# A change to a kernel

A Trainium2 kernel in Tile for eight cores. Each change is traced through the code before it is run; then its result is given, and at the end why.

## The inputs

From the reference program:

~~~python
kernel_name = 'mk_conv_attn_hybrid_d2_conv_nhwc768_r4_b21587'
~~~

The reference program's inputs, by name, type and shape, before any split over the cores:

~~~text
x: bfloat16 [16, 16, 16, 192]
L0_conv_W1: bfloat16 [48, 192]
L0_conv_b1: bfloat16 [48]
L0_conv_W2: bfloat16 [192, 48]
L0_conv_b2: bfloat16 [192]
L1_attn_Wq: bfloat16 [192, 192]
L1_attn_bq: bfloat16 [192]
L1_attn_Wk: bfloat16 [192, 16]
L1_attn_bk: bfloat16 [16]
L1_attn_Wv: bfloat16 [192, 16]
L1_attn_bv: bfloat16 [16]
L1_ffn_gate_w: bfloat16 [8, 192]
L1_ffn_gate_bank: bfloat16 [8, 192, 384]
L1_ffn_up_bank: bfloat16 [8, 192, 384]
L1_ffn_down_bank: bfloat16 [8, 384, 192]
~~~

## The kernel

This version passes the check below.

~~~python
import ml_dtypes
import numpy as np
import concourse.bass as bass
from concourse import mybir
from concourse.libnrt import PhysicalAddress, get_dma_mask_from_physical, logical_to_physical_core_id
F32 = mybir.dt.float32
BF16 = mybir.dt.bfloat16
F16 = mybir.dt.float16
ACT = mybir.ActivationFunctionType
ALU = mybir.AluOpType
AX = mybir.AxisListType
def input_shard_spec():
    return {"x": (("core_a", "core_b", "hbm"), None, None, None)}
def _lowpass():
    n, line = 16, 4
    k = np.arange(n)
    f = np.exp(-2j * np.pi * np.outer(k, k) / n)
    keep = np.zeros(n)
    keep[n // 2 - line:n // 2 + line] = 1.0
    keep = np.fft.ifftshift(keep)
    a = np.conj(f) @ np.diag(keep) @ f / n
    return np.real(np.kron(a, a))
def _consts():
    p = _lowpass()
    order = np.arange(256).reshape(128, 2)
    pt = np.zeros((128, 2, 2, 128), np.float32)
    for j in range(2):
        for jo in range(2):
            pt[:, j, jo, :] = p[np.ix_(order[:, jo], order[:, j])].T
    return np.eye(128, dtype=np.float32).astype(ml_dtypes.bfloat16), pt.reshape(128, 512).astype(np.float16)
def kernel(tc, ins, outs):
    nc = tc.nc
    out = outs[0][:, :, :, :]
    x = ins["x"][:, :, :, :].rearrange("i h w c -> i (h w) c")
    c1_np, c2_np = _consts()
    c1_d = nc.inline_tensor(c1_np, "c_first")
    c2_d = nc.inline_tensor(c2_np, "c_second")
    PE, DVE, ACTE = mybir.EngineType.PE, mybir.EngineType.DVE, mybir.EngineType.Activation
    with (
        tc.sbuf_pool(name="cst", bufs=1) as cst,
        tc.sbuf_pool(name="wrk", bufs=2) as wrk,
        tc.sbuf_pool(name="hid", bufs=4) as hid,
        tc.psum_pool(name="ps", bufs=8) as ps,
    ):
        xt = [cst.tile([128, 416], BF16, name=f"xt{i}") for i in range(2)]
        c1 = cst.tile([128, 128], BF16, name="c1")
        pm = cst.tile([128, 2, 256], F16, name="pm")
        w1g = cst.tile([128, 256], BF16, name="w1g")
        gwn = cst.tile([128, 256], BF16, name="gwn")
        b1r = cst.tile([128, 48], BF16, name="b1r")
        w1t = cst.tile([128, 2, 48], BF16, name="w1t")
        gwt = cst.tile([128, 2, 8], BF16, name="gwt")
        w2n = cst.tile([128, 2, 128], BF16, name="w2n")
        bvb = cst.tile([128, 16], BF16, name="bvb")
        ext = cst.tile([128, 3, 192], BF16, name="ext")
        wvx = cst.tile([128, 3, 16], BF16, name="wvx")
        wa = [cst.tile([128, 8, 384], BF16, name=f"w_{n}_a") for n in ("g", "u")]
        wt = cst.tile([128, 8, 384], BF16, name="w_tail")
        wd = cst.tile([128, 8, 3, 192], BF16, name="w_d")
        g = [cst.tile([128, 2, 128], BF16, name=f"g{i}") for i in range(2)]
        inv = [cst.tile([128, 256], BF16, name=f"inv{i}") for i in range(2)]
        xn = [cst.tile([128, 2, 256], F16, name=f"xn{i}") for i in range(2)]
        scr = cst.tile([128, 2], F32, name="scr")
        pos = cst.tile([128, 128], BF16, name="pos")
        neg = cst.tile([128, 128], BF16, name="neg")
        half = cst.tile([128, 2], F32, name="half")
        idh = cst.tile([128, 128], F16, name="idh")
        csn = cst.tile([128, 16], F32, name="csn")
        ident = c1[:]
        zed = cst.tile([128, 512], BF16, name="zed")
        with tc.manual_schedule(engines={PE, DVE, ACTE, mybir.EngineType.Pool, mybir.EngineType.SP}):
            nc.vector.memset(zed[:], 0.0)
            nc.vector.memset(wvx[:], 0.0)
            nc.vector.memset(w2n[:], 0.0)
            nc.vector.memset(b1r[:], 0.0)
            nc.vector.memset(w1g[:], 0.0)
            nc.vector.memset(scr[:], 0.0)
            nc.vector.memset(gwn[:], 0.0)
            nc.sync.dma_start(out=xt[0][:, 0:384], in_=x[0].rearrange("(p j) c -> p (j c)", j=2))
            nc.scalar.dma_start(out=c1[:], in_=c1_d[:, :])
            nc.sync.dma_start(out=w1g[0:48, 0:192], in_=ins["L0_conv_W1"][:, :])
            nc.scalar.dma_start(out=b1r[0:1, :], in_=ins["L0_conv_b1"][:].unsqueeze(0))
            nc.scalar.dma_start(out=pm[:], in_=c2_d[:, :].rearrange("p (j t) -> p j t", j=2))
            nc.scalar.activation(scr[:, 1:2], scr[:, 0:1], ACT.Gelu)
            nc.gpsimd.dma_start(out=wvx[0:96, 0:2, :], in_=ins["L1_attn_Wv"][:, :].rearrange("(k p) d -> p k d", k=2))
            nc.sync.dma_start(out=w2n[0:96, :, 0:48], in_=ins["L0_conv_W2"][:, :].rearrange("(k p) d -> p k d", k=2))
            nc.gpsimd.dma_start(out=w2n[0:96, :, 64:65], in_=ins["L0_conv_b2"][:].rearrange("(k p) -> p k", k=2).unsqueeze(2))
            nc.sync.dma_start(out=xt[1][:, 0:384], in_=x[1].rearrange("(p j) c -> p (j c)", j=2))
            nc.gpsimd.dma_start(out=gwn[0:8, 0:192], in_=ins["L1_ffn_gate_w"][:, :])
            nc.gpsimd.dma_start(out=bvb[:], in_=ins["L1_attn_bv"][:].partition_broadcast(128))
            gb, ub, db = (ins[f"L1_ffn_{n}_bank"][:, :, :] for n in ("gate", "up", "down"))
            for e0, e1 in ((0, 1), (1, 2), (2, 4), (4, 6), (6, 8)):
                for k, bank in enumerate((gb, ub)):
                    nc.sync.dma_start(out=wa[k][:, e0:e1, :], in_=bank[e0:e1, 0:128, :].rearrange("e c h -> c e h"))
                    nc.sync.dma_start(out=wt[64 * k:64 * k + 64, e0:e1, :], in_=bank[e0:e1, 128:192, :].rearrange("e c h -> c e h"))
                nc.sync.dma_start(out=wd[:, e0:e1], in_=db[e0:e1].rearrange("e (p b) c -> p e b c", b=3))
            nc.vector.memset(pos[:], 1.0)
            nc.vector.memset(w1t[:], 0.0)
            nc.vector.memset(ext[:, 0:2, :], 0.0)
            for i in range(2):
                nc.vector.memset(xt[i][:, 384:416], 0.0)
            nc.vector.memset(g[0][:], 0.0)
            nc.vector.memset(inv[0][:], 0.0)
            nc.vector.memset(inv[0][64:65, :], 1.0)
            nc.vector.memset(half[:], -0.5)
            nc.vector.memset(neg[:], -1.0)
            nc.gpsimd.memset(g[1][:], 0.0)
            nc.gpsimd.memset(inv[1][:], 0.0)
            nc.gpsimd.memset(inv[1][64:65, :], 1.0)
        def bank_(dt=F32, cols=512):
            return ps.tile([128, cols], dt, name="bk", tag="bk")
        def aux_(dt=F32, cols=512):
            return bank_(dt, cols)
        def warm(n, cols=512):
            pz = aux_()
            for _ in range(n):
                nc.tensor.matmul(pz[:, 0:cols], lhsT=zed[:, 0:128], rhs=zed[:, 0:cols], start=True, stop=True, skip_group_check=True)
        xtt = [cst.tile([128, 2, 256], BF16, name=f"xtt{i}") for i in range(2)]
        t1 = [cst.tile([128, 2, 192], F32, name=f"t1_{i}") for i in range(2)]
        xnt = [cst.tile([128, 2, 256], F16, name=f"xnt{i}") for i in range(2)]
        wgt = [cst.tile([128, 2, 8], F32, name=f"wgt{i}") for i in range(2)]
        def prep_a():
            pw = bank_(BF16, 1024)
            for k in range(2):
                nc.tensor.transpose(pw[:, k * 128:(k + 1) * 128], w1g[:, k * 96:k * 96 + 128], ident)
            nc.vector.tensor_copy(w1t[0:96, :, :], pw[0:96, 0:256].rearrange("p (k m) -> p k m", k=2)[:, :, 0:48])
        def prep_b():
            for k in range(2):
                nc.vector.tensor_copy(ext[0:96, k, k * 96:(k + 1) * 96], c1[0:96, 0:96])
            nc.vector.tensor_copy(idh[:], ident)
        def prep_c():
            pw = bank_(BF16, 1024)
            for k in range(2):
                nc.tensor.transpose(pw[:, k * 128:(k + 1) * 128], w2n[:, k, :], ident)
            nc.vector.tensor_copy(ext[:, 2, :].rearrange("p (k c) -> p k c", k=2), pw[:, 0:256].rearrange("p (k c) -> p k c", k=2)[:, :, 0:96])
            pr = bank_()
            for k in range(2):
                nc.tensor.matmul(pr[:, 0:16], lhsT=w2n[:, k, :], rhs=wvx[:, k, :], start=(k == 0), stop=(k == 1), skip_group_check=True)
            for k in range(2):
                nc.tensor.matmul(pr[:, 16:32], lhsT=neg[:], rhs=wvx[:, k, :], start=False, stop=(k == 1), skip_group_check=True)
            nc.vector.tensor_copy(wvx[:, 2, :], pr[:, 0:16])
            nc.vector.tensor_copy(csn[:], pr[:, 16:32])
        def prep_d():
            pw = aux_(BF16, 1024)
            for k in range(2):
                nc.tensor.transpose(pw[:, k * 128:(k + 1) * 128], gwn[:, k * 128:(k + 1) * 128], ident)
            nc.vector.tensor_copy(gwt[:], pw[:, 0:256].rearrange("p (k m) -> p k m", k=2)[:, :, 0:8])
        def front(i):
            for k in range(2):
                px = bank_(BF16, 1024)
                for j in range(2):
                    c0 = j * 192 + k * 96
                    nc.tensor.transpose(px[:, j * 128:(j + 1) * 128], xt[i][:, c0:c0 + 128], ident)
                if i == 0 and k == 0:
                    nc.vector.tensor_copy(xtt[i][:, k, :], px[:, 0:256])
                else:
                    nc.scalar.activation(xtt[i][:, k, :], px[:, 0:256], ACT.Copy)
            yield "xtt"
            pg = bank_()
            for j in range(2):
                for k in range(2):
                    nc.tensor.matmul(pg[:, j * 48:(j + 1) * 48], lhsT=xtt[i][:, k, j * 128:(j + 1) * 128], rhs=w1t[:, k, :], start=(j == 0 and k == 0), stop=False, skip_group_check=True)
                nc.tensor.matmul(pg[:, j * 48:(j + 1) * 48], lhsT=pos[:], rhs=b1r[:], start=False, stop=True, skip_group_check=True)
            nc.scalar.activation(g[i][:, :, 0:48], pg[:, 0:96].rearrange("p (j d) -> p j d", j=2), ACT.Gelu)
            yield "gelu"
            pt = ps.tile([128, 2, 208], F32, name="pt", tag="bk")
            for j in range(2):
                for k in range(2):
                    nc.tensor.matmul(pt[:, j, 0:192], lhsT=xtt[i][:, k, j * 128:(j + 1) * 128], rhs=ext[:, k, :], start=(j == 0 and k == 0), stop=False, skip_group_check=True)
            yield "tx"
            pv = bank_()
            for j in range(2):
                nc.tensor.matmul(pv[:, 0:256], lhsT=g[i][:, j, :], rhs=pm[:, j, :], start=(j == 0), stop=(j == 1))
            nc.scalar.activation(inv[i][0:48, :], pv[0:48, 0:256], ACT.Abs)
            yield "inv"
            for j in range(2):
                for k in range(2):
                    nc.tensor.matmul(pt[:, j, 192:208], lhsT=xtt[i][:, k, j * 128:(j + 1) * 128], rhs=wvx[:, k, :], start=False, stop=False, skip_group_check=True)
            for j in range(2):
                iv = inv[i][:, j * 128:(j + 1) * 128]
                nc.tensor.matmul(pt[:, j, 0:192], lhsT=iv, rhs=ext[:, 2, :], start=False, stop=True, skip_group_check=True)
                nc.tensor.matmul(pt[:, j, 192:208], lhsT=iv, rhs=wvx[:, 2, :], start=False, stop=True, skip_group_check=True)
            yield "t"
            mv = [wrk.tile([128, 2, 2], F32, name=f"mv{k}") for k in range(2)]
            rs = [wrk.tile([128, 2], F32, name=f"rs{k}") for k in range(2)]
            vc = wrk.tile([128, 2, 16], F32, name="vc")
            vs = wrk.tile([128, 2, 16], F32, name="vs")
            def stats(k, j, src, eps=True):
                st = wrk.tile([128, 6], F32, name=f"st{k}{j}")
                nc.vector.bn_stats(st[:], src)
                nc.vector.bn_aggr(mv[k][:, j, :], st[:])
                if eps:
                    nc.vector.tensor_scalar(rs[k][:, j:j + 1], mv[k][:, j, 1:2], 1e-5, None, op0=ALU.add)
                    nc.gpsimd.tensor_tensor(rs[k][:, j:j + 1], rs[k][:, j:j + 1], half[:, 0:1], op=ALU.pow)
            def heads(ap):
                return ap.rearrange("p (n d) -> p n d", d=16)
            def vsum(j):
                nc.vector.scalar_tensor_tensor(vs[:, j, :], in0=vc[:, j, :], scalar=rs[0][:, j:j + 1], in1=bvb[:], op0=ALU.mult, op1=ALU.add)
            def resid(j):
                nc.vector.tensor_add(heads(t1[i][:, j, :]), heads(pt[:, j, 0:192]), vs[:, j, :].unsqueeze(1).broadcast_to([128, 12, 16]))
            def norm(j):
                o = nc.vector.tensor_scalar(xn[i][:, j, 0:192], t1[i][:, j, :], mv[1][:, j, 0:1], rs[1][:, j:j + 1], op0=ALU.subtract, op1=ALU.mult)
                nc.vector.tensor_copy(xn[i][:, j, 192:256], xn[i][:, j, 128:192])
                return o
            if i == 0:
                for j in range(2):
                    stats(0, j, pt[:, j, 0:192])
                for j in range(2):
                    nc.vector.scalar_tensor_tensor(vc[:, j, :], in0=csn[:], scalar=mv[0][:, j, 0:1], in1=pt[:, j, 192:208], op0=ALU.mult, op1=ALU.add)
                yield "ln0"
                vsum(0)
                resid(0)
                st = [wrk.tile([128, 6], F32, name=f"sl{j}") for j in range(2)]
                nc.vector.bn_stats(st[0][:], t1[i][:, 0, :])
                vsum(1)
                nc.vector.bn_aggr(mv[1][:, 0, :], st[0][:])
                resid(1)
                nc.vector.tensor_scalar(rs[1][:, 0:1], mv[1][:, 0, 1:2], 1e-5, None, op0=ALU.add)
                nc.gpsimd.tensor_tensor(rs[1][:, 0:1], rs[1][:, 0:1], half[:, 0:1], op=ALU.pow)
                stats(1, 1, t1[i][:, 1, :])
                for j in range(2):
                    last = norm(j)
            else:
                ts = cst.tile([128, 2, 208], F32, name="ts")
                nc.scalar.activation(ts[:], pt[:], ACT.Copy)
                yield "ts"
                b2 = [128, 2, 16]
                for j in range(2):
                    stats(0, j, ts[:, j, 0:192], eps=False)
                nc.gpsimd.tensor_scalar(rs[0][:], mv[0][:, :, 1], 1e-5, None, op0=ALU.add)
                nc.gpsimd.tensor_tensor(rs[0][:], rs[0][:], half[:], op=ALU.pow)
                nc.gpsimd.tensor_mul(vc[:], csn[:].unsqueeze(1).broadcast_to(b2), mv[0][:, :, 0:1].broadcast_to(b2))
                nc.gpsimd.tensor_add(vc[:], vc[:], ts[:, :, 192:208])
                nc.gpsimd.tensor_mul(vs[:], vc[:], rs[0][:].unsqueeze(2).broadcast_to(b2))
                nc.gpsimd.tensor_add(vs[:], vs[:], bvb[:].unsqueeze(1).broadcast_to(b2))
                for j in range(2):
                    nc.gpsimd.tensor_add(heads(t1[i][:, j, :]), heads(ts[:, j, 0:192]), vs[:, j, :].unsqueeze(1).broadcast_to([128, 12, 16]))
                yield "ln1"
                for j in range(2):
                    stats(1, j, t1[i][:, j, :], eps=False)
                nc.gpsimd.tensor_scalar(rs[1][:], mv[1][:, :, 1], 1e-5, None, op0=ALU.add)
                nc.gpsimd.tensor_tensor(rs[1][:], rs[1][:], half[:], op=ALU.pow)
                yield "ln2"
                for j in range(2):
                    last = norm(j)
            px = [bank_(F16, 1024) if i == 0 else aux_(F16, 1024) for k in range(2)]
            yield last
            for j in range(2):
                for k in range(2):
                    nc.tensor.transpose(px[k][:, j * 128:(j + 1) * 128], xn[i][:, j, k * 128:(k + 1) * 128], idh[:])
                if i == 0 and j == 0:
                    warm(1)
            if i == 0:
                nc.vector.tensor_copy(xnt[i][:, 0, :], px[0][:, 0:256])
            else:
                nc.scalar.activation(xnt[i][:, 0, :], px[0][:, 0:256], ACT.Copy)
            nc.scalar.activation(xnt[i][:, 1, :], px[1][:, 0:256], ACT.Copy)
            yield "xn"
            pl = aux_()
            for j in range(2):
                for k in range(2):
                    nc.tensor.matmul(pl[:, j * 8:(j + 1) * 8], lhsT=xnt[i][:, k, j * 128:(j + 1) * 128], rhs=gwt[:, k, :], start=(j == 0 and k == 0), stop=(k == 1), skip_group_check=True)
            yield "logits"
            lg = wrk.tile([128, 2, 8], F32, name="lg")
            nc.vector.tensor_copy(lg[:], pl[:, 0:16].rearrange("p (j e) -> p j e", j=2))
            b8 = [128, 2, 8]
            mx = wrk.tile(b8, F32, name="mx")
            for j in range(2):
                nc.vector.max(mx[:, j, :], lg[:, j, :])
            d = wrk.tile(b8, F32, name="d")
            nc.vector.tensor_sub(d[:], mx[:, :, 0:1].broadcast_to(b8), lg[:])
            th = wrk.tile(b8, F32, name="th")
            nc.scalar.activation(th[:], d[:], ACT.Tanh, scale=0.5)
            me = wrk.tile(b8, F32, name="me")
            nc.vector.tensor_tensor(me[:], lg[:], mx[:, :, 1:2].broadcast_to(b8), op=ALU.is_ge)
            nc.vector.tensor_scalar(th[:], th[:], 1.0, None, op0=ALU.add)
            ee = wrk.tile(b8, F32, name="ee")
            nc.vector.reciprocal(ee[:], th[:])
            nc.vector.tensor_scalar(ee[:], ee[:], 2.0, -1.0, op0=ALU.mult, op1=ALU.add)
            s12 = wrk.tile([128, 2], F32, name="s12")
            zz = wrk.tile([128, 2], F32, name="zz")
            nc.vector.tensor_mul(me[:], me[:], ee[:])
            nc.vector.reduce_sum(zz[:], ee[:], axis=AX.X)
            nc.vector.reduce_sum(s12[:], me[:], axis=AX.X)
            nc.vector.scalar_tensor_tensor(s12[:], in0=zz[:], scalar=1e-8, in1=s12[:], op0=ALU.mult, op1=ALU.add)
            nc.vector.reciprocal(s12[:], s12[:])
            nc.vector.tensor_mul(wgt[i][:], me[:], s12[:].unsqueeze(2).broadcast_to(b8))
            yield "router"
        every = cst.tile([128, 8, 2, 2, 192], BF16, name="every")
        t2 = [cst.tile([128, 2, 192], BF16, name=f"t2_{i}") for i in range(2)]
        def gate_up(i, e0, **hooks):
            blocks = [(e0 + q, b) for q in range(2) for b in range(3)]
            pa = [bank_() for _ in range(6)]
            for n, (e, b) in enumerate(blocks):
                m, sl = n // 2, slice((n % 2) * 256, (n % 2) * 256 + 256)
                for k in range(2):
                    r = slice(64 * k, 64 * k + 64)
                    nc.tensor.matmul(pa[2 * m + k][:, sl], lhsT=wt[r, e, b::3], rhs=xnt[i][r, 1, :], start=(n % 2 == 0), stop=False, skip_group_check=True)
            hooks.get("tails", list)()
            hs = []
            for m in range(3):
                for k in range(2):
                    for n in (2 * m, 2 * m + 1):
                        e, b = blocks[n]
                        nc.tensor.matmul(pa[2 * m + k][:, (n % 2) * 256:(n % 2) * 256 + 256], lhsT=wa[k][:, e, b::3], rhs=xnt[i][:, 0, :], start=False, stop=True, skip_group_check=True)
                s = hid.tile([128, 512], BF16, name="s")
                nc.scalar.activation(s[:], pa[2 * m][:], ACT.Silu)
                h = hid.tile([128, 2, 256], BF16, name="h", bufs=7)
                nc.vector.tensor_mul(h[:].rearrange("p b t -> p (b t)"), pa[2 * m + 1][:], s[:])
                hs += [h[:, 0, :], h[:, 1, :]]
                hooks.get(f"m{m}", list)()
            return hs
        def down(i, e, hs):
            y = ps.tile([128, 2, 192], F32, name="y", tag="bk")
            for b in range(3):
                for j in range(2):
                    nc.tensor.matmul(y[:, j, :], lhsT=hs[b][:, j * 128:(j + 1) * 128], rhs=wd[:, e, b, :], start=(b == 0 and j == 0), stop=(b == 2), skip_group_check=True)
            if i == 1 and e % 2 == 0:
                for j in range(2):
                    nc.vector.scalar_tensor_tensor(t1[i][:, j, :], in0=y[:, j, :], scalar=wgt[i][:, j, e:e + 1], in1=t1[i][:, j, :], op0=ALU.mult, op1=ALU.add)
            else:
                yw = hid.tile([128, 2, 192], F32, name="yw")
                for j in range(2):
                    nc.scalar.activation(yw[:, j, :], y[:, j, :], ACT.Copy, scale=wgt[i][:, j, e:e + 1])
                dst = t2[i] if e == 7 else t1[i]
                (nc.gpsimd if i == 0 else nc.vector).tensor_add(dst[:], yw[:], t1[i][:])
        def down_last(i, e0, hs):
            for q in range(2):
                for j in range(2):
                    e = e0 + q
                    y = bank_()
                    for b in range(3):
                        nc.tensor.matmul(y[:, 0:192], lhsT=hs[3 * q + b][:, j * 128:(j + 1) * 128], rhs=wd[:, e, b, :], start=(b == 0), stop=(b == 2))
                    dst = t2[i] if q else t1[i]
                    nc.vector.scalar_tensor_tensor(dst[:, j, :], in0=y[:, 0:192], scalar=wgt[i][:, j, e:e + 1], in1=t1[i][:, j, :], op0=ALU.mult, op1=ALU.add)
        fr = [front(0), front(1)]
        def go(i, upto):
            for s in fr[i]:
                if s == upto or (upto == "xl" and not isinstance(s, str)):
                    return s
        with tc.manual_schedule(engines={PE, ACTE, DVE, mybir.EngineType.Pool}):
            warm(6)
            prep_b()
            go(0, "xtt")
            prep_a()
            warm(1)
            go(0, "gelu")
            go(0, "tx")
            go(0, "inv")
            prep_c()
            go(0, "t")
            prep_d()
            go(0, "ln0")
            go(1, "xtt")
            go(1, "gelu")
            nc.scalar.activation(scr[:, 1:2], g[1][:, 0, 0:1], ACT.Silu)
            go(1, "tx")
            go(1, "inv")
            warm(6)
            go(0, "xl")
            go(0, "xn")
            go(1, "t")
            go(1, "ts")
            go(1, "ln1")
            pairs = [(i, e) for i in range(2) for e in range(0, 8, 2)]
            prev = None
            for n, (i, e) in enumerate(pairs):
                if prev:
                    (pi, pe), ph = prev
                if n + 1 == len(pairs):
                    hs = gate_up(i, e, tails=lambda: down(pi, pe, ph[0:3]), m1=lambda: down(pi, pe + 1, ph[3:6]))
                    prev = (i, e), hs
                    break
                hs = gate_up(i, e, **({"tails": lambda: go(n // 4, "logits")} if n in (0, 4) else {}))
                if prev:
                    down(pi, pe, ph[0:3])
                    if n == 3:
                        go(1, "xn")
                    down(pi, pe + 1, ph[3:6])
                if n in (0, 4):
                    go(n // 4, "router")
                if n == 1:
                    go(1, "ln2")
                if n == 2:
                    go(1, "xl")
                prev = (i, e), hs
            down_last(*prev[0], prev[1])
        out_v = out.rearrange("(r i) h w c -> i r (h w) c", i=2).rearrange("i r (p j) c -> i p r j c", j=2)
        with tc.collective(replica_groups=[list(range(8))], shared_outs=[every[:]], sems=2) as cc:
            for i in range(2):
                for arm in tc.SwitchCoreId([mybir.EngineType.Pool], n=128):
                    rank = arm.logical % 8
                    root = logical_to_physical_core_id(arm.logical - rank)
                    mask = get_dma_mask_from_physical(arm.pa.phys, root)
                    pa = PhysicalAddress.from_phys(root)
                    if rank:
                        cc.remote_dma(every[:, rank, i].rearrange("p j c -> p (j c)"), t2[i][:].rearrange("p j c -> p (j c)"), remote_sem=cc.sems[i], dma_engine_mask=mask, pid=pa.pnc, routing_id=pa.rid)
                    else:
                        if i == 0:
                            cc.wait_entry_barrier(synchronizes=[every[:]])
                        total = 0
                        for r in range(1, 8):
                            total += bin(get_dma_mask_from_physical(logical_to_physical_core_id(arm.logical + r), root)).count("1")
                        cc.wait_inc(cc.sems[i], total, acquire=[every[:, 1:8, i]])
                for arm in tc.SwitchCoreId([mybir.EngineType.SP], n=128):
                    if arm.logical % 8 == 0:
                        nc.sync.dma_start(out=out_v[i, :, 0], in_=t2[i][:])
                        for r0, r1 in ((1, 5), (5, 8)):
                            nc.sync.dma_start(out=out_v[i, :, r0:r1], in_=every[:, r0:r1, i])
~~~

## The check

Each version is built for the chip and then run in the instruction-level simulator with its race detector on. The run must end, and the outputs must be finite and agree with the reference within bounds. A version can fail by a data race, a semaphore race, a deadlock, NaN or inf, wrong values, a read of memory that it has not written, or a refusal by the build. The simulator fills memory that was never written with NaN and refuses most reads of bytes that still belong to an earlier tile. Tile gives a tile its slot at its first write; tiles of one tag take their slots in the order in which the code first writes them, while other ready work may be reordered; a deadlock over slots is found when the kernel is built.

## Change 1, to the kernel above

~~~diff
--- before.py
+++ after.py
@@ -65,15 +65,16 @@
         neg = cst.tile([128, 128], BF16, name="neg")
         half = cst.tile([128, 2], F32, name="half")
         idh = cst.tile([128, 128], F16, name="idh")
+        eps = cst.tile([128, 1], F32, name="eps")
         csn = cst.tile([128, 16], F32, name="csn")
         ident = c1[:]
         zed = cst.tile([128, 512], BF16, name="zed")
         with tc.manual_schedule(engines={PE, DVE, ACTE, mybir.EngineType.Pool, mybir.EngineType.SP}):
+            nc.vector.memset(w1g[:], 0.0)
+            nc.vector.memset(b1r[:], 0.0)
+            nc.vector.memset(wvx[:], 0.0)
             nc.vector.memset(zed[:], 0.0)
-            nc.vector.memset(wvx[:], 0.0)
             nc.vector.memset(w2n[:], 0.0)
-            nc.vector.memset(b1r[:], 0.0)
-            nc.vector.memset(w1g[:], 0.0)
             nc.vector.memset(scr[:], 0.0)
             nc.vector.memset(gwn[:], 0.0)
             nc.sync.dma_start(out=xt[0][:, 0:384], in_=x[0].rearrange("(p j) c -> p (j c)", j=2))
@@ -104,6 +105,7 @@
             nc.vector.memset(inv[0][64:65, :], 1.0)
             nc.vector.memset(half[:], -0.5)
             nc.vector.memset(neg[:], -1.0)
+            nc.vector.memset(eps[:], 1e-5)
             nc.gpsimd.memset(g[1][:], 0.0)
             nc.gpsimd.memset(inv[1][:], 0.0)
             nc.gpsimd.memset(inv[1][64:65, :], 1.0)
@@ -161,25 +163,32 @@
                 for k in range(2):
                     nc.tensor.matmul(pg[:, j * 48:(j + 1) * 48], lhsT=xtt[i][:, k, j * 128:(j + 1) * 128], rhs=w1t[:, k, :], start=(j == 0 and k == 0), stop=False, skip_group_check=True)
                 nc.tensor.matmul(pg[:, j * 48:(j + 1) * 48], lhsT=pos[:], rhs=b1r[:], start=False, stop=True, skip_group_check=True)
+            pt = [ps.tile([128, 208], F32, name="pt", tag="bk") for _ in range(2)]
+            def vraw():
+                for j in range(2):
+                    for k in range(2):
+                        nc.tensor.matmul(pt[j][:, 192:208], lhsT=xtt[i][:, k, j * 128:(j + 1) * 128], rhs=wvx[:, k, :], start=False, stop=False, skip_group_check=True)
+            for j in range(2):
+                for k in range(2):
+                    nc.tensor.matmul(pt[j][:, 0:192], lhsT=xtt[i][:, k, j * 128:(j + 1) * 128], rhs=ext[:, k, :], start=(k == 0), stop=False, skip_group_check=True)
+            if i == 1:
+                vraw()
+            yield "tx"
             nc.scalar.activation(g[i][:, :, 0:48], pg[:, 0:96].rearrange("p (j d) -> p j d", j=2), ACT.Gelu)
             yield "gelu"
-            pt = ps.tile([128, 2, 208], F32, name="pt", tag="bk")
-            for j in range(2):
-                for k in range(2):
-                    nc.tensor.matmul(pt[:, j, 0:192], lhsT=xtt[i][:, k, j * 128:(j + 1) * 128], rhs=ext[:, k, :], start=(j == 0 and k == 0), stop=False, skip_group_check=True)
-            yield "tx"
             pv = bank_()
             for j in range(2):
                 nc.tensor.matmul(pv[:, 0:256], lhsT=g[i][:, j, :], rhs=pm[:, j, :], start=(j == 0), stop=(j == 1))
+            yield "inv_mm"
             nc.scalar.activation(inv[i][0:48, :], pv[0:48, 0:256], ACT.Abs)
             yield "inv"
-            for j in range(2):
-                for k in range(2):
-                    nc.tensor.matmul(pt[:, j, 192:208], lhsT=xtt[i][:, k, j * 128:(j + 1) * 128], rhs=wvx[:, k, :], start=False, stop=False, skip_group_check=True)
+            if i == 0:
+                vraw()
+            yield "tv"
             for j in range(2):
                 iv = inv[i][:, j * 128:(j + 1) * 128]
-                nc.tensor.matmul(pt[:, j, 0:192], lhsT=iv, rhs=ext[:, 2, :], start=False, stop=True, skip_group_check=True)
-                nc.tensor.matmul(pt[:, j, 192:208], lhsT=iv, rhs=wvx[:, 2, :], start=False, stop=True, skip_group_check=True)
+                nc.tensor.matmul(pt[j][:, 0:192], lhsT=iv, rhs=ext[:, 2, :], start=False, stop=True, skip_group_check=True)
+                nc.tensor.matmul(pt[j][:, 192:208], lhsT=iv, rhs=wvx[:, 2, :], start=False, stop=True, skip_group_check=True)
             yield "t"
             mv = [wrk.tile([128, 2, 2], F32, name=f"mv{k}") for k in range(2)]
             rs = [wrk.tile([128, 2], F32, name=f"rs{k}") for k in range(2)]
@@ -197,32 +206,39 @@
             def vsum(j):
                 nc.vector.scalar_tensor_tensor(vs[:, j, :], in0=vc[:, j, :], scalar=rs[0][:, j:j + 1], in1=bvb[:], op0=ALU.mult, op1=ALU.add)
             def resid(j):
-                nc.vector.tensor_add(heads(t1[i][:, j, :]), heads(pt[:, j, 0:192]), vs[:, j, :].unsqueeze(1).broadcast_to([128, 12, 16]))
+                nc.vector.tensor_add(heads(t1[i][:, j, :]), heads(pt[j][:, 0:192]), vs[:, j, :].unsqueeze(1).broadcast_to([128, 12, 16]))
             def norm(j):
                 o = nc.vector.tensor_scalar(xn[i][:, j, 0:192], t1[i][:, j, :], mv[1][:, j, 0:1], rs[1][:, j:j + 1], op0=ALU.subtract, op1=ALU.mult)
                 nc.vector.tensor_copy(xn[i][:, j, 192:256], xn[i][:, j, 128:192])
                 return o
+            def rstd(k):
+                nc.scalar.activation(rs[k][:], mv[k][:, :, 1], ACT.Sqrt, bias=eps[:])
+            def stats2(k, src):
+                st = [wrk.tile([128, 6], F32, name=f"st{k}{j}") for j in range(2)]
+                for j in range(2):
+                    nc.vector.bn_stats(st[j][:], src(j))
+                for j in range(2):
+                    nc.vector.bn_aggr(mv[k][:, j, :], st[j][:])
             if i == 0:
-                for j in range(2):
-                    stats(0, j, pt[:, j, 0:192])
-                for j in range(2):
-                    nc.vector.scalar_tensor_tensor(vc[:, j, :], in0=csn[:], scalar=mv[0][:, j, 0:1], in1=pt[:, j, 192:208], op0=ALU.mult, op1=ALU.add)
-                yield "ln0"
-                vsum(0)
-                resid(0)
-                st = [wrk.tile([128, 6], F32, name=f"sl{j}") for j in range(2)]
-                nc.vector.bn_stats(st[0][:], t1[i][:, 0, :])
-                vsum(1)
-                nc.vector.bn_aggr(mv[1][:, 0, :], st[0][:])
-                resid(1)
-                nc.vector.tensor_scalar(rs[1][:, 0:1], mv[1][:, 0, 1:2], 1e-5, None, op0=ALU.add)
-                nc.gpsimd.tensor_tensor(rs[1][:, 0:1], rs[1][:, 0:1], half[:, 0:1], op=ALU.pow)
-                stats(1, 1, t1[i][:, 1, :])
-                for j in range(2):
-                    last = norm(j)
+                stats2(0, lambda j: pt[j][:, 0:192])
+                rstd(0)
+                for j in range(2):
+                    nc.vector.scalar_tensor_tensor(vc[:, j, :], in0=csn[:], scalar=mv[0][:, j, 0:1], in1=pt[j][:, 192:208], op0=ALU.mult, op1=ALU.add)
+                nc.vector.reciprocal(rs[0][:], rs[0][:])
+                for j in range(2):
+                    vsum(j)
+                for j in range(2):
+                    resid(j)
+                stats2(1, lambda j: t1[i][:, j, :])
+                rstd(1)
+                nc.vector.reciprocal(rs[1][:], rs[1][:])
+                for j in range(2):
+                    last = nc.vector.tensor_scalar(xn[i][:, j, 0:192], t1[i][:, j, :], mv[1][:, j, 0:1], rs[1][:, j:j + 1], op0=ALU.subtract, op1=ALU.mult)
+                nc.vector.tensor_copy(xn[i][:, :, 192:256], xn[i][:, :, 128:192])
             else:
                 ts = cst.tile([128, 2, 208], F32, name="ts")
-                nc.scalar.activation(ts[:], pt[:], ACT.Copy)
+                for j in range(2):
+                    nc.scalar.activation(ts[:, j, :], pt[j][:], ACT.Copy)
                 yield "ts"
                 b2 = [128, 2, 16]
                 for j in range(2):
@@ -245,16 +261,14 @@
                     last = norm(j)
             px = [bank_(F16, 1024) if i == 0 else aux_(F16, 1024) for k in range(2)]
             yield last
-            for j in range(2):
-                for k in range(2):
+            for k in range(2) if i == 0 else (1, 0):
+                for j in range(2):
                     nc.tensor.transpose(px[k][:, j * 128:(j + 1) * 128], xn[i][:, j, k * 128:(k + 1) * 128], idh[:])
-                if i == 0 and j == 0:
-                    warm(1)
-            if i == 0:
-                nc.vector.tensor_copy(xnt[i][:, 0, :], px[0][:, 0:256])
-            else:
-                nc.scalar.activation(xnt[i][:, 0, :], px[0][:, 0:256], ACT.Copy)
-            nc.scalar.activation(xnt[i][:, 1, :], px[1][:, 0:256], ACT.Copy)
+            for k in (1, 0):
+                if i == 0:
+                    nc.vector.tensor_copy(xnt[i][:, k, :], px[k][:, 0:256])
+                else:
+                    nc.scalar.activation(xnt[i][:, k, :], px[k][:, 0:256], ACT.Copy)
             yield "xn"
             pl = aux_()
             for j in range(2):
@@ -310,12 +324,12 @@
                 hs += [h[:, 0, :], h[:, 1, :]]
                 hooks.get(f"m{m}", list)()
             return hs
-        def down(i, e, hs):
+        def down(i, e, hs, dve=False):
             y = ps.tile([128, 2, 192], F32, name="y", tag="bk")
             for b in range(3):
                 for j in range(2):
                     nc.tensor.matmul(y[:, j, :], lhsT=hs[b][:, j * 128:(j + 1) * 128], rhs=wd[:, e, b, :], start=(b == 0 and j == 0), stop=(b == 2), skip_group_check=True)
-            if i == 1 and e % 2 == 0:
+            if dve or i == 1 and e % 2 == 0:
                 for j in range(2):
                     nc.vector.scalar_tensor_tensor(t1[i][:, j, :], in0=y[:, j, :], scalar=wgt[i][:, j, e:e + 1], in1=t1[i][:, j, :], op0=ALU.mult, op1=ALU.add)
             else:
@@ -339,39 +353,45 @@
                 if s == upto or (upto == "xl" and not isinstance(s, str)):
                     return s
         with tc.manual_schedule(engines={PE, ACTE, DVE, mybir.EngineType.Pool}):
-            warm(6)
+            warm(5)
             prep_b()
             go(0, "xtt")
             prep_a()
             warm(1)
             go(0, "gelu")
-            go(0, "tx")
             go(0, "inv")
+            nc.scalar.activation(scr[:, 1:2], inv[0][:, 0:1], ACT.Sqrt)
             prep_c()
+            go(0, "tv")
             go(0, "t")
             prep_d()
-            go(0, "ln0")
             go(1, "xtt")
+            go(1, "tx")
+            warm(9)
+            go(0, "xl")
             go(1, "gelu")
             nc.scalar.activation(scr[:, 1:2], g[1][:, 0, 0:1], ACT.Silu)
-            go(1, "tx")
-            go(1, "inv")
-            warm(6)
-            go(0, "xl")
             go(0, "xn")
-            go(1, "t")
-            go(1, "ts")
-            go(1, "ln1")
+            def early():
+                go(0, "logits")
+                go(1, "inv_mm")
             pairs = [(i, e) for i in range(2) for e in range(0, 8, 2)]
             prev = None
             for n, (i, e) in enumerate(pairs):
                 if prev:
                     (pi, pe), ph = prev
                 if n + 1 == len(pairs):
-                    hs = gate_up(i, e, tails=lambda: down(pi, pe, ph[0:3]), m1=lambda: down(pi, pe + 1, ph[3:6]))
+                    def pre():
+                        down(pi, pe, ph[0:3], dve=True)
+                        down(pi, pe + 1, ph[3:6], dve=True)
+                    hs = gate_up(i, e, tails=pre)
                     prev = (i, e), hs
                     break
-                hs = gate_up(i, e, **({"tails": lambda: go(n // 4, "logits")} if n in (0, 4) else {}))
+                hs = gate_up(i, e, **({"tails": early} if n == 0 else {"tails": lambda: go(1, "logits")} if n == 4 else {}))
+                if n == 0:
+                    go(1, "inv")
+                    go(1, "t")
+                    go(1, "ts")
                 if prev:
                     down(pi, pe, ph[0:3])
                     if n == 3:
@@ -379,6 +399,8 @@
                     down(pi, pe + 1, ph[3:6])
                 if n in (0, 4):
                     go(n // 4, "router")
+                if n == 0:
+                    go(1, "ln1")
                 if n == 1:
                     go(1, "ln2")
                 if n == 2:
~~~

### Trace

**Step 1. The diff, hunk by hunk.**
- Constants: new `eps` [128,1] F32. Five memsets are reordered, and `memset(eps[:], 1e-5)` is added.
- `front`: `pt` changes from one [128,2,208] tile to two [128,208] tiles, still tag "bk". `vraw()` is split out, and runs before "tx" for i = 1 and after "inv" for i = 0. The Gelu moves after "tx". New stops "inv_mm" and "tv" appear.
- Statistics for i = 0: ScalarE `Sqrt` with bias `eps` plus a VectorE reciprocal replace the Pool `pow`. `stats2` is new. The i = 1 `ts` copy becomes two copies.
- Transposes: the k/j loop order changes, the inner `warm(1)` goes, and the evacuation engines change.
- `down` gains `dve`.
- Driver: warm counts and order change. `early` runs logits of 0 and "inv_mm" of 1 inside the first `gate_up`. "inv", "t", "ts" and "ln1" of 1 move behind it. The last pair uses `pre`.

**Step 2. Constants.** `eps` is 4 bytes per partition, written by VectorE before the first `rstd`. As a [128,1] F32 pointer bias it is a legal ScalarE operand. The memset reorder touches distinct tiles, and each memset still precedes the DMA into its tile. Nothing is lost here.

**Step 3. Does accumulation in the split `pt` still work?** For each j the first matmul is `pt[j][:, 0:192]` with `start=(k == 0)`. It clears the written bits of the bank over all four quadrants. k = 1 adds.

`vraw` then writes columns 192:208 with `start=False`: k = 0 finds clear bits and overwrites, k = 1 adds. The `iv` matmuls add last. The Trainium skill's PSUM page gives this idiom: start only on the first matmul in the bank, disjoint columns after. For i = 1 `vraw` reads `wvx[:, 0:2]`, filled by a memset and a DMA, while `prep_c` writes `wvx[:, 2]`; prep_c is also called earlier. The values are right.

**Step 4. The new statistics.** `mv[k][:, :, 1]` is [128,2] with step 2, and `rs[k]` is [128,2]. The result is sqrt(var + 1e-5), then its reciprocal, which equals the former power of -0.5 up to table error. `vsum` reads `rs[0]` after the reciprocal on the same engine, with waits generated by the framework. `vc` reads `mv[0]` and one PSUM tensor, `pt[j][:, 192:208]`; the other operands are in SBUF, so one PSUM tensor input is respected. The preload `Sqrt` of `inv[0][:, 0:1]` reads zeros, absolute values and a one: no NaN. Correct.

**Step 5. Transposes and `xnt`.** Both px tiles are written in full over columns 0:256 before either copy, in either loop order. `xn[:, :, 192:256]` is filled by the merged copy before the transposes. `xnt` gets both k halves. Closed by `for k in (1, 0):`.

**Step 6. How many "bk" slots are live before the first `gate_up`?** The pool has `bufs=8`, and a PSUM tile is padded to a bank, so 8 slots fill all 8 banks.

Calls: `go(1, "xtt")` writes two px, which are evacuated. `go(1, "tx")` writes pg(1), then pt0(1) and pt1(1). Together with pt0(0) and pt1(0) that makes 5. `warm(9)` makes 6, and that tile has no reader. px(0) twice makes 8 at most, with the warm tile free once its matmuls end. This fits.

`go(1, "gelu")` frees pg(1). `go(0, "xl")` has read pt(0), freeing two. `go(0, "xn")` frees px(0). Left at entry to `gate_up(0, 0)`: pt0(1) and pt1(1), which is 2 slots. Their last readers are the two `ts` copies, called only after `gate_up` returns.

**Step 7. Does `gate_up(0, 0, tails=early)` fit?** The tail loop runs six blocks: n = 0 has m = 0, writing pa[0] and pa[1]; n = 1 the same banks at columns 256:512; n = 2 writes pa[2], pa[3]; n = 5 has m = 2, writing pa[4], pa[5]. All six are first written before the hook. Live: 2 + 6 = 8 of 8.

Then `hooks.get("tails", list)()` runs `early`. `go(0, "logits")` first writes `pl = aux_()`, a ninth tile. `go(1, "inv_mm")` would write `pv`, a tenth.

**Step 8. Can any of the eight be released first?**
- pa[0] and pa[1] are released after the Silu and the multiply of m = 0. Those need the `wa` matmuls with `stop=True`, which come after the hook on TensorE.
- pt0(1) and pt1(1) are released after the `ts` copies. Those need the `iv` matmuls, which need `inv[1]`, which needs `pv`, which stands behind `pl`.

So `pl` waits for a slot whose release depends on TensorE work issued behind `pl`.

**Step 9. Could TensorE run the `wa` matmuls before `pl`?** They depend only on `xnt[0]`, `wa` and the pa banks, so a free scheduler could pull them up, and the first-write order would still hold. The region, however, is `with tc.manual_schedule(engines={PE, ACTE, DVE, mybir.EngineType.Pool})`, and PE is named in it; read literally, written order is kept on those engines. The definition of `manual_schedule` is not printed, so this is the one soft spot.

The version before agrees with that reading: it called `go(1, "ts")` before the loop, leaving 6 + `pl` = 7 in the same place.

**Step 10. The remaining places.** At n = 4, six pa and `pl` make 7, since pt(1) and px(1) are gone by then. In the last pair, `pre` writes two y tiles beside six pa: 8, which fits, and each y is freed by VectorE operations that need nothing further from TensorE. `down` with `dve=True` for e = 4 and 5 updates `t1[1]`, as before. `down_last` still writes `t2[1]` for e = 7. The collective is untouched.

**Step 11. Forecast.** The arithmetic, the flags and the new operands hold. The slot count does not: splitting `pt` and postponing the `ts` copies leaves two banks held through the first `gate_up`, whose six accumulators fill the rest before `pl` and `pv` ask for two more. With TensorE kept in written order this is a cycle on every schedule, met when the kernel is built. The expected result is a deadlock over PSUM slots.

Verdict before the run: it deadlocks (chance of passing: 15 in 100).

### Result

The version deadlocked.

~~~text
concourse.bass_interp.DeadlockException: Deadlock detected!
Tile bk_370 (needed by I-371, InstMatmult from kernel.py::276) is waiting for a slot of tag 'bk' (without tag= or offset=, a tile's tag is its name) of pool 'ps' (bufs=8); all of that tag's slots are held by bk_352, bk_353, bk_354, bk_355, bk_356, bk_357, pt_291, pt_292.
If the tiles on a line above must be live at the same time, raise bufs= for their tag or give some of them another tag.
Core 0, ins I-372, InstMatmult from kernel.py::276 deadlocked waiting for instruction I-371, InstMatmult from kernel.py::276 to start in instruction I-372
Core 0, ins I-373, InstMatmult from kernel.py::276 deadlocked waiting for instruction I-372, InstMatmult from kernel.py::276 to start in instruction I-373
Core 0, ins I-376, InstMatmult from kernel.py::181 deadlocked waiting for instruction I-371, InstMatmult from kernel.py::276 to start in instruction I-376
Core 0, ins I-376, InstMatmult from kernel.py::181 deadlocked waiting for instruction I-374, InstMatmult from kernel.py::276 to start in instruction I-376
Core 0, ins I-377, InstMatmult from kernel.py::181 deadlocked waiting for instruction I-376, InstMatmult from kernel.py::181 to start in instruction I-377
Core 0, ins I-378, InstMatmult from kernel.py::319 deadlocked waiting for instruction I-377, InstMatmult from kernel.py::181 to start in instruction I-378
Core 0, ins I-379, InstMatmult from kernel.py::319 deadlocked waiting for instruction I-378, InstMatmult from kernels/tile_own_9
~~~

## Trying a fix

Steps 6 to 9 found it. The message's waiting bk_370 is `pl`; bk_352 to bk_357 are the six `pa`, and pt_291 and pt_292 the two unread `pt[j]` of front(1). The repair can give `early` releases issued ahead of it; `m0` has two.

~~~diff
--- before.py
+++ after.py
@@ -388,5 +388,5 @@
                     prev = (i, e), hs
                     break
-                hs = gate_up(i, e, **({"tails": early} if n == 0 else {"tails": lambda: go(1, "logits")} if n == 4 else {}))
+                hs = gate_up(i, e, **({"m0": early} if n == 0 else {"tails": lambda: go(1, "logits")} if n == 4 else {}))
                 if n == 0:
                     go(1, "inv")
~~~

At hook `m0` the Silu and the multiply that last read pa[0] and pa[1] are already issued and need no later TensorE work. `pl` and `pv` take those two slots, so the count stays at 8. The `ts` copies then free both pt tiles before the second pair. The risk is a hidden fault in the new statistics or in a later slot count; n = 4 needs 7 slots and the last pair 8, so it looks small. Chance of passing: 88 in 100.

The patched version passed the check.

The pass confirms that `early` finds its two slots at hook `m0`, and that the hazard its forecast feared in the statistics and the later counts fails no check; the patched version was not run on a chip. The patch cures the fault for the check. It keeps the split `pt` and the late `ts` copies, and gives up only the place of the logits and of the `inv_mm` matmuls before the first `wa` matmuls. Hook `m1` should serve too, untested.

## Why change 1 failed

The rule is in the message and the code: `bufs=8` gives tag `bk` eight slots, TensorE keeps its written order under `manual_schedule`, and a hook may first write a tile only if some slot is free or is released by work that does not stand behind the hook on that engine. Before the change, `go(1, "ts")` ran ahead of the loop, so no `pt` tile was live in the first `gate_up`, and the `tails` hook there asked for `pl` alone.

On a chip. The build stops while the instructions are being ordered, so no program exists and nothing reaches a chip.

The trace in hindsight. The forecast was right. Steps 7 and 8 decided it. Step 9 rested on the unprinted definition of `manual_schedule`; the result supports its reading, since I-378 waits behind I-377 and I-376 waits for I-374, so TensorE kept its written order. Step 9's count of 7 for the kernel before the change holds, as does step 10's count of 8 for the last pair, an arrangement that the patched version keeps. Step 7's second request, `pv`, would also have lacked a slot; in the patched version it stays in the hook and takes the second of the two slots released at `m0`.

To carry over. When a change splits a PSUM tile or moves its last reader behind a block that fills the pool, count the live slots of the tag at each hook's first write and, if none is free, check whether every release that could supply one waits for work issued after that write on the same engine.
